# A change to a kernel

A Trainium2 kernel in raw Bass for eight cores. Each change is traced through the code before it is run; then its result is given, and at the end why.

## The inputs

From the reference program:

~~~python
kernel_name = 'mk_sandwich_d1_jaxref_1024_7ab660'
~~~

The reference program's inputs, by name, type and shape, before any split over the cores:

~~~text
L0_attn_x: float32 [8, 2048, 1024]
L0_attn_Wq: float32 [1024, 1024]
L0_attn_bq: float32 [1024]
L0_attn_Wk: float32 [1024, 1024]
L0_attn_bk: float32 [1024]
L0_attn_Wv: float32 [1024, 1024]
L0_attn_bv: float32 [1024]
L0_attn_Wo: float32 [1024, 1024]
L0_attn_bo: float32 [1024]
L0_ffn_ln1_g: float32 [1024]
L0_ffn_ln1_b: float32 [1024]
L0_ffn_ln2_g: float32 [1024]
L0_ffn_ln2_b: float32 [1024]
L0_ffn_Wq: float32 [1024, 1024]
L0_ffn_bq: float32 [1024]
L0_ffn_Wk: float32 [1024, 1024]
L0_ffn_bk: float32 [1024]
L0_ffn_Wv: float32 [1024, 1024]
L0_ffn_bv: float32 [1024]
L0_ffn_Wp: float32 [1024, 1024]
L0_ffn_bp: float32 [1024]
L0_ffn_gate_W: float32 [1024, 8]
L0_ffn_gate_b: float32 [8]
L0_ffn_exp_W1: float32 [8, 1024, 4096]
L0_ffn_exp_b1: float32 [8, 4096]
L0_ffn_exp_W2: float32 [8, 4096, 1024]
L0_ffn_exp_b2: float32 [8, 1024]
~~~

## The kernel

This version passes the check below. Parts that the changes do not touch are left out, as marked.

~~~python
import numpy as np
import ml_dtypes
from contextlib import ExitStack
import concourse.bass as bass
import concourse.mybir as mybir
from concourse.alu_op_type import AluOpType as OP
import concourse.bass_utils as bass_utils
F32 = mybir.dt.float32
BF16 = mybir.dt.bfloat16
I32 = mybir.dt.int32
AF = mybir.ActivationFunctionType
AX = mybir.AxisListType
D = 1024
T = 2048
NT = 16
NKC = 8
NPAIR = 8
NE = 8
LN_EPS = 1e-5
NEG = -1.0e9
UNIT0 = [0, 32, 96, 192]
N_UNIT = 320
CONV = [0, 1, 2, 3, 4, 5, 8, 9, 10, 11, 12, 13]
PACE = [10 * n // 3 for n in range(168)]
RING = 7
GROUPS = [("T", 0, 0, 0, 4), ("K", 0, 0, 0, 8), ("V", 0, 0, 0, 8), ("Q", 0, 0, 0, 8), ("T", 0, 1, 0, 4)]
# ... lines 27 to 42 left out
DONE = {}
# ... lines 44 to 46 left out
    DONE[_k, _a, _s] = _n
    DONE[_k, _a, _s, _i] = _n
N_GROUP = _n
BESIDE = {(0, 0): [("K", 0, 1), ("V", 0, 1), ("Q", 0, 1), ("T", 0, 2)],
# ... lines 51 to 57 left out
TAIL = [("O", 1, 3), ("T", 2, 2), ("L", 2, 2), ("T", 2, 3), ("L", 2, 3)]
COUNT = {"K": 8, "V": 8, "Q": 8, "O": 8, "T": 4, "B": 2, "L": 1}
STEPS = {"K": 8, "V": 8, "Q": 8, "O": 8, "T": 2, "B": 8, "L": 4}
H_SLOT = [[0, 1, 3, 4], [4, 2, 0, 1], [1, 1, 1, 1]]
Q_SLOT = [[2, 0, 1, 3], [3, 4, 2, 0]]
def share(a, qs, k):
    total = sum(COUNT[g[0]] * STEPS[g[0]] for g in BESIDE[a, qs])
    units = 8 * (4 * qs + 4) - 4
    return min(total, total * (k + 1) // units)
def context_step(i):
    return max(i + 2, 5 + i // 2)
NV = 39
TRASH = T
FAR = 1.0e6
def build_nc():
    nc = bass.Bass("TRN2", target_bir_lowering=False)
    def din(name, shape, dt=F32):
        return nc.dram_tensor(name, shape, dt, kind="ExternalInput").ap()
# ... lines 76 to 91 left out
    out_h = nc.dram_tensor("out", [T, D], F32, kind="ExternalOutput").ap()
    x1s_h = nc.dram_tensor("x1s", [T, D], F32, kind="Internal").ap()
    u_h = nc.dram_tensor("u_rows", [T + 128, D], F32, kind="Internal").ap()
    h2_h = nc.dram_tensor("h2_rows", [T + 128, D], BF16, kind="Internal").ap()
    web_h = nc.dram_tensor("web", [(NE - 1) * 6 * 128, 8192], BF16, kind="Internal").ap()
    wb_h = [nc.dram_tensor("wb%d" % i, [128, NKC * D], BF16, kind="Internal").ap() for i in range(5)]
    x_r = x_h.rearrange("(t p) d -> t p d", p=128)
    out_r = out_h.rearrange("(t p) d -> t p d", p=128)
    x1s_r = x1s_h.rearrange("(t p) d -> t p d", p=128)
    with ExitStack() as ctx:
        def sbt(name, shape, dt):
            return ctx.enter_context(nc.sbuf_tensor(name, shape, dt))
        def psb(name, shape, dt):
            return ctx.enter_context(nc.psum_tensor(name, shape, dt))
        def sem(name):
            return ctx.enter_context(nc.semaphore(name))
        identb = sbt("IDB", [128, 128], BF16)[:]
        MASK = sbt("MASK", [128, 128], BF16)
        PPB = sbt("PPB", [128, 80], F32)
        GWSB = sbt("GWSB", [128, 64], BF16)
        GB = sbt("GB", [128, 8], F32)
        LG = sbt("LG", [128, 128], F32)
        ST = sbt("ST", [128, 48], F32)
        XM = sbt("XM", [128, 16], F32)
        XR2 = sbt("XR2", [128, 32], F32)
        att_ctx = ExitStack()
        def sba(name, shape, dt):
            return att_ctx.enter_context(nc.sbuf_tensor(name, shape, dt))
        KT = sba("KT", [128, 16384], BF16)
        VT = sba("VT", [128, 16384], BF16)
        WS = [None, None, None]
        for i in (0, 2, 1):
            WS[i] = sba("WS%d" % i, [128, 8192], BF16)
        SL = [sba("SL%d" % i, [128, 4096], BF16) for i in range(5)]
        PR = [sba("PR%d" % i, [128, 1024], BF16) for i in range(RING)]
        Z = [sba("Z%d" % i, [128, 4096], BF16) for i in range(2)]
        ONE = sba("ONE", [128, 64], BF16)
        RB = sba("RB", [128, 512], F32)
        BOB = sba("BOB", [128, 1024], F32)
        X = [sba("X%d" % i, [128, 1024], F32) for i in range(2)]
        Y = [sba("Y%d" % i, [128, 1024], F32) for i in range(2)]
        att_ctx.close()
        exp_ctx = ExitStack()
        def sbx(name, shape, dt):
            return exp_ctx.enter_context(nc.sbuf_tensor(name, shape, dt))
        UPP = sbx("UPP", [128, 128], BF16)
        ONES = sbx("ONES", [128, 128], BF16)
        RC = sbx("RC", [128, 480], F32)
        B1A = sbx("B1A", [128, 256], F32)
        OH = sbx("OH", [128, 256], F32)
        RW = sbx("RW", [128, 512], F32)
        MB = sbx("MB", [128, 128], BF16)
        SLI = sbx("SLI", [128, 96], I32)
        WIX = sbx("WIX", [128, NV * 6], I32)
        WJX = sbx("WJX", [128, NV * 4], I32)
        BIX = sbx("BIX", [128, NV], I32)
        VOH = sbx("VOH", [128, NV * 8], F32)
        SB = sbx("SB", [128, 192], BF16)
        IOB = sbx("IOB", [128, 192], BF16)
        WF = sbx("WF", [128, 64], F32)
        META = sbx("META", [128, 2 * NV], I32)
# ... lines 153 to 156 left out
        W1C = [W1P[c // 2][:, (c % 2) * 4096:(c % 2) * 4096 + 4096] for c in range(6)] + [w[:] for w in W1S]
        W2C = [W2P[c // 2][:, (c % 2) * 4096:(c % 2) * 4096 + 4096] for c in range(6)] + [w[:] for w in W2S]
        MID = sbx("MID", [128, 2 * 4096], BF16)
        XG = [sbx("XG%d" % i, [128, 1024], BF16) for i in range(4)]
        XT = [sbx("XT%d" % i, [128, 1024], BF16) for i in range(2)]
        YS = [sbx("YS%d" % i, [128, 1024], F32) for i in range(2)]
# ... lines 163 to 168 left out
        cS = psb("cS", [128, 512], F32)
        fb = [psb("fb%d" % i, [128, 512], F32) for i in range(2)]
        banks = [sc[0][:, 0:512], sc[0][:, 512:1024], sc[1][:, 0:512], sc[1][:, 512:1024], cV[:], cS[:], fb[0][:], fb[1][:]]
        XL = [X[tt % 2][:] if tt < 12 else SL[3 + (tt - 12) // 2][:].bitcast(F32)[:, (tt % 2) * 1024:(tt % 2) * 1024 + 1024]
              for tt in range(NT)]
        FX = [W1C[tt // 2].bitcast(F32)[:, (tt % 2) * 1024:(tt % 2) * 1024 + 1024] for tt in range(NT)]
        FU = [W2C[tt // 2].bitcast(F32)[:, (tt % 2) * 1024:(tt % 2) * 1024 + 1024] for tt in range(NT)]
        banksb = [b.bitcast(BF16) for b in banks]
# ... lines 177 to 187 left out
        EPS = ST[:, 24:25]
# ... lines 189 to 197 left out
        METAF = META[:].bitcast(F32)
        AH = [YS[0][:].bitcast(BF16), YS[1][:].bitcast(BF16)]
        HT = B2B[:].bitcast(BF16)[:, 0:32 * NV]
        BV = MID[:, 0:5 * 32 * NV]
        d_const = sem("d_const")
        d_gw = sem("d_gw")
        d_x = [sem("d_x%d" % i) for i in range(4)]
        d_ws = [sem("d_ws%d" % i) for i in range(3)]
        d_wl = [sem("d_wl%d" % i) for i in range(3)]
        d_cw = [sem("d_cw%d" % i) for i in range(5)]
        d_bob = sem("d_bob")
        d_x1s = [sem("d_x1s0"), sem("d_x1s1")]
        d_route = sem("d_route")
        d_zero = sem("d_zero")
        d_cv = [sem("d_cv0"), sem("d_cv1")]
        d_ust = [sem("d_ust0"), sem("d_ust1")]
        d_xl = [sem("d_xl%d" % i) for i in range(4)]
        d_h2 = sem("d_h2")
        d_xg = [sem("d_xg%d" % i) for i in range(4)]
        d_w1 = [sem("d_w1_%d" % i) for i in range(8)]
        d_w2 = [sem("d_w2_%d" % i) for i in range(8)]
# ... lines 219 to 226 left out
        v_z = sem("v_z")
# ... lines 228 to 230 left out
        v_x1 = sem("v_x1")
        v_u = sem("v_u")
# ... lines 233 to 243 left out
        t_f = sem("t_f")
# ... lines 245 to 249 left out
        t_h = sem("t_h")
# ... lines 251 to 256 left out
        s_gelu = sem("s_gelu")
# ... lines 258 to 260 left out
        W_K, W_V, W_Q, W_O = [0, 1], [1, 2], [2, 0], [0, 1]
        XR = [X[0], X[1], Y[0], Y[1]]
        def sp(q):
            q.dma_start(out=identb, in_=identb_h).then_inc(d_const, 16)
            for tt in range(4):
                q.dma_start(out=XR[tt][:], in_=x_r[tt]).then_inc(d_x[tt], 16)
            q.dma_start(out=PPB[:], in_=pp_h).then_inc(d_const, 16)
            q.dma_start(out=MASK[:], in_=mask_h).then_inc(d_const, 16)
            q.dma_start(out=GB[:], in_=gb_h.partition_broadcast(128)).then_inc(d_const, 16)
            for tt in range(4, NT):
                q.wait_ge(v_z, tt - 3)
                q.dma_start(out=XR[tt % 4][:], in_=x_r[tt]).then_inc(d_x[tt % 4], 16)
            q.wait_ge(v_set, 1)
            for k in range(2):
                q.dma_start(out=u_h[TRASH:TRASH + 128, k * 512:(k + 1) * 512], in_=RB[:]).then_inc(d_zero, 16)
            q.dma_start(out=h2_h[TRASH:TRASH + 128, :], in_=RB[:].bitcast(BF16)).then_inc(d_zero, 16)
            q.dma_start(out=BOB[:], in_=abo_h.partition_broadcast(128)).then_inc(d_bob, 16)
            for sl in range(2):
                q.wait_ge(v_z, 13 + sl)
                q.dma_start(out=X[sl][:], in_=x_r[sl]).then_inc(d_x[sl], 16)
            q.wait_ge(d_cw[0], 16)
            q.wait_ge(t_f, DONE["K", 0, 3])
            q.dma_start(out=WS[0][:], in_=wb_h[0]).then_inc(d_wl[0], 16)
            q.wait_ge(d_cw[1], 16)
            q.wait_ge(t_f, DONE["V", 0, 3])
            q.dma_start(out=WS[1][:], in_=wb_h[1]).then_inc(d_wl[1], 16)
            q.wait_ge(d_cw[2], 16)
            q.wait_ge(t_f, DONE["Q", 0, 3])
            q.dma_start(out=WS[2][:], in_=wb_h[2]).then_inc(d_wl[2], 16)
            for tt in range(NT):
                sl = tt % 2
                if tt == 14:
                    q.wait_ge(d_cw[3], 16)
                    q.wait_ge(t_f, DONE["O", 0, 3, 3])
                    q.dma_start(out=WS[0][:], in_=wb_h[3]).then_inc(d_wl[0], 16)
                q.wait_ge(v_x1, tt + 1)
                q.dma_start(out=x1s_r[tt], in_=X[sl][:]).then_inc(d_x1s[sl], 16)
                if 1 <= tt < NT - 1:
                    q.wait_ge(v_z, 16 + tt)
                    q.wait_ge(d_x1s[1 - sl], 16 * ((tt - 1) // 2 + 1))
                    q.dma_start(out=X[1 - sl][:], in_=x_r[tt + 1]).then_inc(d_x[1 - sl], 16)
            q.wait_ge(v_f, DONE["O", 0, 3])
            q.dma_start(out=BOB[:], in_=fbp_h.partition_broadcast(128)).then_inc(d_bob, 16)
            for sl in range(2):
                q.wait_ge(v_z, 31 + sl)
                q.wait_ge(d_x1s[sl], 16 * 8)
                q.dma_start(out=X[sl][:], in_=x1s_r[sl]).then_inc(d_x[sl], 16)
            q.wait_ge(d_cw[4], 16)
            q.wait_ge(t_f, DONE["K", 1, 3])
            q.dma_start(out=WS[1][:], in_=wb_h[4]).then_inc(d_wl[1], 16)
            for tt in range(NT):
                sl = tt % 2
                if tt == 13:
                    q.wait_ge(t_c, 2 * N_UNIT)
                    q.dma_start(out=UPP[:], in_=upper_h).then_inc(d_route, 16)
                    q.dma_start(out=RC[:], in_=rc_h).then_inc(d_route, 16)
                    q.dma_start(out=B1A[:], in_=eb1_h).then_inc(d_route, 16)
                if tt == 8:
                    for k in range(4):
                        q.wait_ge(t_f, DONE["O", 1, k // 2])
                        q.dma_start(out=XL[12 + k], in_=x1s_r[12 + k]).then_inc(d_xl[k], 16)
                q.wait_ge(v_u, tt + 1)
                q.dma_start(out=u_h[tt * 128:(tt + 1) * 128, :], in_=XL[tt]).then_inc(d_ust[sl], 16)
                if 1 <= tt < 11:
                    q.wait_ge(v_z, 32 + tt)
                    q.wait_ge(d_ust[1 - sl], 16 * ((tt - 1) // 2 + 1))
                    q.dma_start(out=X[1 - sl][:], in_=x1s_r[tt + 1]).then_inc(d_x[1 - sl], 16)
                q.wait_ge(v_z, 33 + tt)
                q.dma_start(out=h2_h[tt * 128:(tt + 1) * 128, :],
                            in_=Z[(tt // 4) % 2][:, (tt % 4) * 1024:(tt % 4 + 1) * 1024]).then_inc(d_h2, 16)
            q.wait_ge(t_h, NV * 32)
            for tt in range(NT):
                q.dma_start(out=FX[tt], in_=x1s_r[tt]).then_inc(d_fx, 16)
            q.wait_ge(t_y, NV * 8)
            q.wait_ge(d_add, 16 * NV)
            for tt in range(NT):
                q.dma_start(out=FU[tt], in_=u_h[tt * 128:(tt + 1) * 128, :]).then_inc(d_fu[tt], 16)
            for tt in range(NT):
                q.wait_ge(v_out, tt + 1)
                q.dma_start(out=out_r[tt], in_=FX[tt]).then_inc(d_out, 16)
            q.wait_ge(d_out, 16 * NT)
        def pool(g):
            for tt in range(4):
                g.wait_ge(d_x[tt], 16)
            g.dma_start(out=wslot(0), in_=wsrc(aW["k"])).then_inc(d_ws[0], 16)
            g.dma_start(out=wslot(1), in_=wsrc(aW["v"])).then_inc(d_ws[1], 16)
# ... lines 347 to 371 left out
            def load_first(w_h, chunk, signal, c):
                for h in range(2):
                    g.dma_start(out=chunk[:, h * 2048:(h + 1) * 2048],
                                in_=w_h[c * 256:(c + 1) * 256, :].rearrange("(p h) x -> h p x", h=2)[h]).then_inc(signal, 16)
            def load_pair(v, j, pair, signal):
                at = v * 6 + j
                g.indirect_dma_start(out=pair[:], out_offset=None, in_=web_h,
                                     in_offset=bass.IndirectOffsetOnAxis(ap=WIX[:, at:at + 1], axis=0),
                                     bounds_check=last_row, oob_is_err=False).then_inc(signal, 16)
            def load_f32(v, w_h, c, chunk, signal):
                for h in range(2):
                    at = v * 4 + 2 * (c - 6) + h
                    g.indirect_dma_start(out=chunk[:, h * 2048:(h + 1) * 2048], out_offset=None, in_=w_h,
                                         in_offset=bass.IndirectOffsetOnAxis(ap=WJX[:, at:at + 1], axis=0),
                                         bounds_check=last_f32, oob_is_err=False).then_inc(signal, 16)
            def load_w1(v, c):
                if c == 0 and v <= 7:
                    for k in range(2):
                        g.wait_ge(d_cv[k], 16 * 12 * v)
                if c < 6:
                    g.wait_ge(t_h, (v - 1) * 32 + 4 * c + 8)
                    load_pair(v, c // 2, W1P[c // 2], d_w1[c])
                else:
                    g.wait_ge(t_h, (v - 1) * 32 + 4 * c + 4)
                    load_f32(v, w1_h, c, W1C[c], d_w1[c])
            def load_w2(v, c):
                if c < 6:
                    g.wait_ge(t_y, (v - 1) * 8 + c + 2)
                    load_pair(v, 3 + c // 2, W2P[c // 2], d_w2[c])
                else:
                    g.wait_ge(t_y, (v - 1) * 8 + c + 1)
                    load_f32(v, w2_h, c, W2C[c], d_w2[c])
            def load_b2(v):
                if v >= 1:
                    g.wait_ge(v_y, 2 * v)
                g.indirect_dma_start(out=B2B[:], out_offset=None, in_=eb2_h,
                                     in_offset=bass.IndirectOffsetOnAxis(ap=BIX[:, v:v + 1], axis=0),
                                     bounds_check=last_expert, oob_is_err=False).then_inc(d_b2, 16)
            def gather_x(v):
                if v >= 4:
                    g.wait_ge(t_xt, v - 3)
                g.indirect_dma_start(out=XG[v % 4][:], out_offset=None, in_=h2_h,
                                     in_offset=bass.IndirectOffsetOnAxis(ap=META[:, 2 * v:2 * v + 1], axis=0),
                                     bounds_check=last_token, oob_is_err=False).then_inc(d_xg[v % 4], 16)
            def add_out(v):
                g.wait_ge(v_ys, v + 1)
                if v >= 1:
                    g.wait_ge(d_add, 16 * v)
                g.indirect_dma_start(out=u_h, out_offset=bass.IndirectOffsetOnAxis(ap=META[:, 2 * v:2 * v + 1], axis=0),
                                     in_=YS[v % 2][:], in_offset=None, compute_op=OP.add).then_inc(d_add, 16)
            g.wait_ge(t_c, 2 * N_UNIT)
            g.wait_ge(t_f, DONE["Q", 1, 3])
            for c in range(8):
                if c >= 1:
                    at = c - 1
                    g.wait_ge(d_w1[at if at >= 6 else at // 2 * 2], 64 if at < 6 and at % 2 == 1 else 32)
                load_first(w1_h, W1C[c], d_w1[c if c >= 6 else c // 2 * 2], c)
            g.wait_ge(v_meta, 1)
            g.wait_ge(v_ix, 1)
            g.wait_ge(t_f, N_GROUP)
            g.wait_ge(v_f, N_GROUP)
            for sl in range(2):
                g.wait_ge(d_ust[sl], 16 * 8)
            g.wait_ge(d_h2, 16 * NT)
            g.wait_ge(d_zero, 48)
            for v in range(3):
                gather_x(v)
# ... lines 439 to 455 left out
        def pe(t):
            count = [0]
            def bank():
                g = count[0]
                if g >= 2:
                    t.wait_ge(v_f, g - 1)
                return g % 2
            def closed(i):
                count[0] += 1
                i.then_inc(t_f, 1)
# ... lines 466 to 510 left out
            def bias_row(a):
                t.wait_ge(d_wl[a], 16 * (a + 1))
                t.wait_ge(v_bv, a + 1)
                for ds in range(2):
                    b = bank()
                    for kc in range(NKC):
                        i = t.matmul(out=fb[b][:], lhsT=bvw[:, kc * 128:(kc + 1) * 128],
                                     rhs=WS[W_O[a]][:, kc * 1024 + ds * 512:kc * 1024 + ds * 512 + 512],
                                     start=(kc == 0), stop=(kc == 7))
                        if kc == 7:
                            closed(i)
                        yield
            def logits(s):
                t.wait_ge(d_gw, 16)
                t.wait_ge(v_f, DONE["T", 2, s])
                b = bank()
                for i4 in range(4):
                    for kc in range(NKC):
                        i = t.matmul(out=fb[b][:, i4 * 8:(i4 + 1) * 8],
                                     lhsT=SL[H_SLOT[2][s]][:, kc * 512 + i4 * 128:kc * 512 + i4 * 128 + 128],
                                     rhs=GWSB[:, kc * 8:(kc + 1) * 8], start=(kc == 0), stop=(kc == 7))
                    if i4 == 3:
                        closed(i)
                    yield
            def work(kind, a, s, first=0, n=None):
                if kind == "T":
                    return turn(a, s)
                if kind == "B":
                    return bias_row(a)
                if kind == "L":
                    return logits(s)
                return project(kind, a, s, first, COUNT[kind] if n is None else n)
# ... lines 543 to 623 left out
            def transpose_x(v):
                t.wait_ge(d_xg[v % 4], 16 * (v // 4 + 1))
                if v >= 1:
                    t.wait_ge(s_gelu, (v - 1) * 32 + 29)
                for kc in range(NKC):
                    i = t.transpose(out=banksb[0][:, kc * 128:(kc + 1) * 128], in_=XG[v % 4][:, kc * 128:(kc + 1) * 128],
                                    identity=identb)
                i.then_inc(t_xt, 1)
            def landed(signals, c, v):
                if c >= 6:
                    t.wait_ge(signals[c], 32 * (v + 1))
                elif c % 2 == 0:
                    t.wait_ge(signals[c], 16 * (v + 4))
            transpose_x(0)
            for v in range(NV):
                for hc in range(32):
                    c = hc // 4
                    if hc % 4 == 0:
                        landed(d_w1, c, v)
                    if hc == 0:
                        t.wait_ge(v_xt, v + 1)
                    if hc >= 4:
                        t.wait_ge(s_gelu, v * 32 + hc - 3)
                    elif hc >= 1 and v >= 1:
                        t.wait_ge(s_gelu, (v - 1) * 32 + 29 + hc)
                    for kc in range(NKC):
                        i = t.matmul(out=banks[hc % 4][:, 0:128], lhsT=W1C[c][:, kc * 512 + (hc % 4) * 128:kc * 512 + (hc % 4) * 128 + 128],
                                     rhs=XT[v % 2][:, kc * 128:(kc + 1) * 128], start=(kc == 0), stop=(kc == NKC - 1))
                    i.then_inc(t_h, 1)
                if v + 1 < NV:
                    transpose_x(v + 1)
# ... lines 655 to 658 left out
                for hc in range(32):
                    c = hc // 4
                    if hc % 4 == 0:
                        landed(d_w2, c, v)
                    t.wait_ge(s_gelu, v * 32 + hc + 1)
                    for ds in range(2):
                        i = t.matmul(out=banks[4 + (v % 2) * 2 + ds], lhsT=MID[:, (v % 2) * 4096 + hc * 128:(v % 2) * 4096 + hc * 128 + 128],
# ... lines 666 to 670 left out
        def dve(v):
# ... lines 672 to 675 left out
            def mine(i):
                own[0] += 1
                return i.then_inc(v_own, 1)
            def stats(src, half):
                if half == 0:
                    v.wait_ge(v_own, own[0])
                mine(v.bn_stats(out=bnsc[:, half * 6:half * 6 + 6], in_=src[:, half * 512:(half + 1) * 512]))
            def deviation(second=None):
# ... lines 684 to 689 left out
                else:
# ... lines 691 to 694 left out
                    v.tensor_scalar(out=vw[:, 1:2], in0=mv[n % 2][:, 1:2], scalar1=1.0 + LN_EPS, scalar2=LN_EPS * LN_EPS,
                                    op0=OP.mult, op1=OP.add).then_inc(v_var, 1)
                asked.append([here[0], here[0], second])
            def answered():
                n = len(asked)
                asked[n - 1][1] = here[0]
                v.wait_ge(v_var, n)
                v.wait_ge(s_rd, n)
                return mv[(n - 1) % 2][:, 0:1], rd[(n - 1) % 2]
            def normal(src, m, rr):
                n = tiles[0]
                slab = n // 4
                if slab >= 2 and n % 4 == 0:
                    a, s = (slab - 2) // 4, (slab - 2) % 4
                    v.wait_ge(t_f, DONE["T", a, s])
                    if slab >= 10:
                        v.wait_ge(d_h2, 16 * 4 * (slab - 9))
                v.wait_ge(v_own, own[0])
                v.tensor_scalar(out=Z[slab % 2][:, (n % 4) * 1024:(n % 4 + 1) * 1024], in0=src, scalar1=m, scalar2=rr,
                                op0=OP.subtract, op1=OP.mult).then_inc(v_z, 1)
                tiles[0] += 1
            def rows():
                for tt in range(NT):
                    x = XR[tt % 4]
                    v.wait_ge(d_x[tt % 4], 16 * (tt // 4 + 1))
                    stats(x, 0)
                    yield
# ... lines 722 to 727 left out
                    normal(x[:], *answered())
                    yield
                for tt in range(NT):
                    x, y = X[tt % 2], Y[tt % 2]
                    v.wait_ge(v_f, count[0])
                    stats(y, 0)
                    yield
# ... lines 735 to 740 left out
                    m, r = answered()
                    mine(v.tensor_scalar(out=y[:], in0=y[:], scalar1=m, scalar2=r, op0=OP.subtract, op1=OP.mult))
                    yield
                    v.wait_ge(d_x[tt % 2], 16 * (4 + tt // 2 + 1))
                    v.wait_ge(v_own, own[0])
                    v.tensor_tensor(out=x[:], in0=y[:], in1=x[:], op=OP.add).then_inc(v_x1, 1)
                    tiles[2] += 1
                    yield
                    v.wait_ge(v_x1, tt + 1)
                    stats(x, 0)
                    yield
# ... lines 752 to 755 left out
                    yield
                    yield
                    answered()
                    normal(x[:], XM[:, tt:tt + 1], XR2[:, 2 * tt + 1:2 * tt + 2])
                    v.wait_ge(v_z, tiles[0])
                    mine(v.scalar_tensor_tensor(out=XM[:, tt:tt + 1], in0=XM[:, tt:tt + 1], scalar=-1.0,
                                                in1=XR2[:, 2 * tt:2 * tt + 1], op0=OP.mult, op1=OP.mult))
                    yield
                for tt in range(NT):
                    x, y = XL[tt], Y[tt % 2]
                    if tt < 12:
                        v.wait_ge(d_x[tt % 2], 16 * (12 + tt // 2 + 1))
                    else:
                        v.wait_ge(d_xl[tt - 12], 16)
                    v.wait_ge(v_f, count[0])
                    v.scalar_tensor_tensor(out=x[:], in0=x[:], scalar=XR2[:, 2 * tt:2 * tt + 1], in1=y[:],
                                           op0=OP.mult, op1=OP.add).then_inc(v_u, 1)
                    tiles[2] += 1
                    yield
                    v.wait_ge(v_u, tt + 1)
                    stats(x, 0)
                    yield
# ... lines 778 to 780 left out
                    yield
                    yield
                    yield
                    normal(x[:], *answered())
                    yield
            norms = rows()
            at = [0, 0]
            def advance(k):
                for _ in range(k):
                    tt = at[0]
                    if tt >= 48 or (tt >= 16 and at[1] == 0 and tiles[1] <= tt - 16):
                        return
                    next(norms)
                    at[1] += 1
                    if at[1] == (6 if tt < 16 else 13 if tt < 32 else 7):
                        at[0], at[1] = tt + 1, 0
            def need_normal(n):
                while tiles[0] < n:
                    before = tuple(at)
                    advance(1)
                    assert tuple(at) != before
            def need_rows(n):
                while tiles[2] < n:
                    before = tuple(at)
                    advance(1)
                    assert tuple(at) != before
            def evict(kind, a, s, first, n):
                hs, qsl = SL[H_SLOT[min(a, 2)][s]], SL[Q_SLOT[min(a, 1)][s]]
                if kind == "T":
                    need_normal(16 * a + 4 * s + 4)
                if kind == "B":
                    mine(v.tensor_copy(out=bvw.rearrange("p (c j) -> p c j", j=128),
                                       in_=bv[a].unsqueeze(2).broadcast_to([128, 8, 128])))
                    v.wait_ge(v_own, own[0])
                    v.tensor_copy(out=spare, in_=bv[a][:, 0:1]).then_inc(v_bv, 1)
                for c in range(first, first + n):
# ... lines 817 to 820 left out
                    if kind == "O":
                        tile = a * 16 + 4 * s + c // 2
                        if c % 2 == 0:
                            need_rows(tile - 1)
                            if 2 <= tile < 18:
                                v.wait_ge(v_x1, tile - 1)
                            if tile >= 18:
                                v.wait_ge(v_u, tile - 17)
                        y = Y[tile % 2][:, (c % 2) * 512:(c % 2) * 512 + 512]
                        bo = BOB[:, (c % 2) * 512:(c % 2) * 512 + 512]
# ... lines 831 to 865 left out
            def work(kind, a, s, first=0, n=None):
                return evict(kind, a, s, first, COUNT[kind] if n is None else n)
            def divide(a, qs, p):
                pair = a * 32 + qs * 8 + p
                v.wait_ge(s_rs, pair + 1)
                v.tensor_tensor(out=SL[Q_SLOT[a][qs]][:, p * 512:(p + 1) * 512], in0=cV[:], in1=RB[:], op=OP.mult).then_inc(v_c, 1)
# ... lines 872 to 911 left out
            def cube(x):
                return x.rearrange("p (t e) -> p t e", e=8)
# ... lines 914 to 924 left out
            def choose(logits, top, hot):
                mine(v.reduce_max(out=top, in_=logits, axis=AX.X))
                v.wait_ge(v_own, own[0])
                mine(v.tensor_tensor(out=wk, in0=logits, in1=over(top), op=OP.is_equal))
                v.wait_ge(v_own, own[0])
                mine(v.scalar_tensor_tensor(out=wk, in0=wk, scalar=-16.0, in1=each(iota8), op0=OP.mult, op1=OP.add))
                v.wait_ge(v_own, own[0])
                mine(v.tensor_reduce(out=km, in_=wk, axis=AX.X, op=OP.min))
                v.wait_ge(v_own, own[0])
                mine(v.tensor_tensor(out=hot, in0=wk, in1=over(km), op=OP.is_equal))
                v.wait_ge(v_own, own[0])
# ... lines 936 to 974 left out
            mine(v.tensor_scalar(out=SLI[:, 64:96], in0=SLI[:, 0:32], scalar1=7, scalar2=None, op0=OP.logical_shift_right))
            v.wait_ge(v_own, own[0])
            mine(v.tensor_copy(out=SB[:, 0:64], in_=SLI[:, 32:96]))
            for sl in range(2):
                v.wait_ge(d_ust[sl], 16 * 8)
            v.wait_ge(d_h2, 16 * NT)
            v.wait_ge(v_own, own[0])
            for k in range(2):
                mine(v.tensor_tensor(out=AH[k].rearrange("p (j q) -> p j q", q=128),
# ... lines 984 to 1045 left out
            def first_bias(n):
                b1t = B1T[:].rearrange("p (h e) -> p h e", e=8)
                if n >= 1:
                    v.wait_ge(v_b1, n)
                mine(v.tensor_tensor(out=b1t, in0=B1A[:].rearrange("p (h e) -> p h e", e=8),
                                     in1=VOH[:, n * 8:(n + 1) * 8].unsqueeze(1).broadcast_to([128, 32, 8]), op=OP.mult))
                v.wait_ge(v_own, own[0])
                if n >= 2:
                    v.wait_ge(s_gelu, (n - 1) * 32)
                v.reduce_sum(out=B1V[n % 2][:], in_=b1t, axis=AX.X).then_inc(v_b1, 1)
            def tokens(n):
                v.wait_ge(t_xt, n + 1)
                if n >= 2:
                    v.wait_ge(t_h, (n - 1) * 32)
                for kc in range(NKC):
                    i = v.tensor_scalar(out=XT[n % 2][:, kc * 128:(kc + 1) * 128], in0=banksb[0][:, kc * 128:(kc + 1) * 128],
                                        scalar1=ln_g[1][:, kc:kc + 1], scalar2=ln_b[1][:, kc:kc + 1], op0=OP.mult, op1=OP.add)
                i.then_inc(v_xt, 1)
# ... lines 1064 to 1096 left out
        def act(s):
            own = [0]
            def mine(i):
                own[0] += 1
                return i.then_inc(s_own, 1)
# ... lines 1102 to 1120 left out
            def invert(a, qs, p):
                pair = a * 32 + qs * 8 + p
                s.wait_ge(t_c, a * N_UNIT + UNIT0[qs] + (p + 1) * (4 * qs + 4))
                if pair >= 1:
                    s.wait_ge(v_c, pair)
                else:
                    s.wait_ge(d_zero, 48)
                mine(s.activation(out=RB[:], in_=cS[:], func=AF.Ln))
                s.wait_ge(s_own, own[0])
                s.activation(out=RB[:], in_=RB[:], func=AF.Exp, scale=-1.0).then_inc(s_rs, 1)
            s.wait_ge(v_set, 3)
            answer(-1)
            for a in range(2):
                late = []
                for qs in range(4):
                    nkt = 4 * qs + 4
                    for p in range(NPAIR):
                        for kt in range(nkt):
# ... lines 1139 to 1143 left out
                            s.activation(out=PR[u % RING][:].rearrange("p (h c) -> p h c", h=2)[:, :, j * 128:512],
                                         in_=sc[u % 2][:].rearrange("p (h c) -> p h c", h=2)[:, :, j * 128:512],
                                         func=AF.Exp).then_inc(s_exp, 1)
                            if kt == nkt - 1:
                                late.append((UNIT0[qs] + p * nkt + context_step(kt), qs, p))
# ... lines 1149 to 1158 left out
            s.wait_ge(s_own, own[0])
            s.activation(out=RW[:, 336:352], in_=RW[:, 496:512], func=AF.Exp, scale=-1.0).then_inc(s_gate, 1)
            for n in range(NV):
                s.wait_ge(v_b1, n + 1)
                for hc in range(32):
                    s.wait_ge(t_h, n * 32 + hc + 1)
                    if n >= 2 and hc == 0:
                        s.wait_ge(t_y, (n - 1) * 8)
                    s.activation(out=MID[:, (n % 2) * 4096 + hc * 128:(n % 2) * 4096 + hc * 128 + 128], in_=banks[hc % 4][:, 0:128], func=AF.Gelu,
                                 bias=B1V[n % 2][:, hc:hc + 1]).then_inc(s_gelu, 1)
            s.wait_ge(d_fx, 16 * NT)
            for tt in range(NT):
                s.wait_ge(v_fin, tt + 1)
# ... lines 1172 to 1176 left out
                s.wait_ge(s_own, own[0])
                s.activation(out=FX[tt], in_=FX[tt], func=AF.Identity, bias=RW[:, 96 + tt:97 + tt]).then_inc(s_fin, 1)
        block = ctx.enter_context(nc.Block())
        @block.tensor
        def _(eng):
            pe(eng)
        @block.vector
        def _(eng):
            dve(eng)
        @block.scalar
        def _(eng):
            act(eng)
        @block.gpsimd
        def _(eng):
            pool(eng)
        @block.sync
        def _(eng):
            sp(eng)
    return nc
_NC_CACHE = None
def kernel(**inputs):
    global _NC_CACHE
    if _NC_CACHE is None:
        _NC_CACHE = build_nc()
# ... lines 1201 to 1245 left out
~~~

## The check

Each version is built for the chip and then run in the instruction-level simulator with its race detector on. The run must end, and the outputs must be finite and agree with the reference within bounds. A version can fail by a data race, a semaphore race, a deadlock, NaN or inf, wrong values, a read of memory that it has not written, or a refusal by the build. The simulator fills memory that was never written with NaN and refuses most reads of bytes that still belong to an earlier tile.

## Change 1, to the kernel above

~~~diff
--- before.py
+++ after.py
@@ -60,6 +60,10 @@
 STEPS = {"K": 8, "V": 8, "Q": 8, "O": 8, "T": 2, "B": 8, "L": 4}
 H_SLOT = [[0, 1, 3, 4], [4, 2, 0, 1], [1, 1, 1, 1]]
 Q_SLOT = [[2, 0, 1, 3], [3, 4, 2, 0]]
+ROOM = [["X0", "X1", "W0", "W1", "W2", "W3", "X0", "X1", "W0", "W1", "X0", "X1", "S0", "S1", "S2", "S3"],
+        ["X0", "X1", "V0", "V1", "V2", "V3", "W0", "W1", "W2", "W3", "X0", "X1", "S0", "S1", "S2", "S3"]]
+def turns(a, tt):
+    return sum(r == ROOM[a][tt] for r in ([] if a == 0 else ROOM[0]) + ROOM[a][:tt + 1])
 def share(a, qs, k):
     total = sum(COUNT[g[0]] * STEPS[g[0]] for g in BESIDE[a, qs])
     units = 8 * (4 * qs + 4) - 4
@@ -169,8 +173,14 @@
         cS = psb("cS", [128, 512], F32)
         fb = [psb("fb%d" % i, [128, 512], F32) for i in range(2)]
         banks = [sc[0][:, 0:512], sc[0][:, 512:1024], sc[1][:, 0:512], sc[1][:, 512:1024], cV[:], cS[:], fb[0][:], fb[1][:]]
-        XL = [X[tt % 2][:] if tt < 12 else SL[3 + (tt - 12) // 2][:].bitcast(F32)[:, (tt % 2) * 1024:(tt % 2) * 1024 + 1024]
-              for tt in range(NT)]
+        part = lambda w, i: w[:].bitcast(F32)[:, i * 1024:(i + 1) * 1024]
+        room = [{"X0": X[0][:], "X1": X[1][:]}, {"X0": X[0][:], "X1": X[1][:]}]
+        for k in range(4):
+            for a in range(2):
+                room[a]["W%d" % k] = part(WS[2], k)
+                room[a]["V%d" % k] = part(WS[0], k)
+                room[a]["S%d" % k] = part(SL[3 * a + k // 2], k % 2)
+        XA = [[room[a][r] for r in ROOM[a]] for a in range(2)]
         FX = [W1C[tt // 2].bitcast(F32)[:, (tt % 2) * 1024:(tt % 2) * 1024 + 1024] for tt in range(NT)]
         FU = [W2C[tt // 2].bitcast(F32)[:, (tt % 2) * 1024:(tt % 2) * 1024 + 1024] for tt in range(NT)]
         banksb = [b.bitcast(BF16) for b in banks]
@@ -206,12 +216,12 @@
         d_wl = [sem("d_wl%d" % i) for i in range(3)]
         d_cw = [sem("d_cw%d" % i) for i in range(5)]
         d_bob = sem("d_bob")
-        d_x1s = [sem("d_x1s0"), sem("d_x1s1")]
+        rooms = ["X0", "X1"] + [r + str(k) for r in "VWS" for k in range(4)]
+        d_in = {r: sem("d_in" + r) for r in rooms}
+        d_back = {r: sem("d_back" + r) for r in rooms}
         d_route = sem("d_route")
         d_zero = sem("d_zero")
         d_cv = [sem("d_cv0"), sem("d_cv1")]
-        d_ust = [sem("d_ust0"), sem("d_ust1")]
-        d_xl = [sem("d_xl%d" % i) for i in range(4)]
         d_h2 = sem("d_h2")
         d_xg = [sem("d_xg%d" % i) for i in range(4)]
         d_w1 = [sem("d_w1_%d" % i) for i in range(8)]
@@ -275,56 +285,77 @@
                 q.dma_start(out=u_h[TRASH:TRASH + 128, k * 512:(k + 1) * 512], in_=RB[:]).then_inc(d_zero, 16)
             q.dma_start(out=h2_h[TRASH:TRASH + 128, :], in_=RB[:].bitcast(BF16)).then_inc(d_zero, 16)
             q.dma_start(out=BOB[:], in_=abo_h.partition_broadcast(128)).then_inc(d_bob, 16)
-            for sl in range(2):
-                q.wait_ge(v_z, 13 + sl)
-                q.dma_start(out=X[sl][:], in_=x_r[sl]).then_inc(d_x[sl], 16)
+            def bring(a, tt):
+                r = ROOM[a][tt]
+                n = turns(a, tt)
+                if n >= 2:
+                    q.wait_ge(d_back[r], 16 * (n - 1))
+                q.dma_start(out=XA[a][tt], in_=(x_r if a == 0 else x1s_r)[tt]).then_inc(d_in[r], 16)
+            for tt in range(2):
+                q.wait_ge(v_z, 13 + tt)
+                bring(0, tt)
             q.wait_ge(d_cw[0], 16)
             q.wait_ge(t_f, DONE["K", 0, 3])
             q.dma_start(out=WS[0][:], in_=wb_h[0]).then_inc(d_wl[0], 16)
+            q.wait_ge(t_f, DONE["Q", 0, 3])
+            for tt in range(2, 6):
+                bring(0, tt)
             q.wait_ge(d_cw[1], 16)
             q.wait_ge(t_f, DONE["V", 0, 3])
             q.dma_start(out=WS[1][:], in_=wb_h[1]).then_inc(d_wl[1], 16)
-            q.wait_ge(d_cw[2], 16)
-            q.wait_ge(t_f, DONE["Q", 0, 3])
-            q.dma_start(out=WS[2][:], in_=wb_h[2]).then_inc(d_wl[2], 16)
             for tt in range(NT):
-                sl = tt % 2
                 if tt == 14:
                     q.wait_ge(d_cw[3], 16)
                     q.wait_ge(t_f, DONE["O", 0, 3, 3])
                     q.dma_start(out=WS[0][:], in_=wb_h[3]).then_inc(d_wl[0], 16)
                 q.wait_ge(v_x1, tt + 1)
-                q.dma_start(out=x1s_r[tt], in_=X[sl][:]).then_inc(d_x1s[sl], 16)
-                if 1 <= tt < NT - 1:
-                    q.wait_ge(v_z, 16 + tt)
-                    q.wait_ge(d_x1s[1 - sl], 16 * ((tt - 1) // 2 + 1))
-                    q.dma_start(out=X[1 - sl][:], in_=x_r[tt + 1]).then_inc(d_x[1 - sl], 16)
+                q.dma_start(out=x1s_r[tt], in_=XA[0][tt]).then_inc(d_back[ROOM[0][tt]], 16)
+                if tt in (3, 4, 5, 6):
+                    q.wait_ge(v_z, 16 + tt - 2)
+                    bring(0, tt + 3)
+                if tt in (8, 9):
+                    q.wait_ge(v_z, 16 + tt - 1)
+                    bring(0, tt + 2)
+                    q.wait_ge(t_f, DONE["O", 0, 1])
+                    bring(0, tt + 4)
+                if tt == 11:
+                    q.wait_ge(v_z, 16 + 10)
+                    for k in range(4):
+                        q.wait_ge(d_back["W%d" % k], 32 if k < 2 else 16)
+                    q.wait_ge(d_cw[2], 16)
+                    q.dma_start(out=WS[2][:], in_=wb_h[2]).then_inc(d_wl[2], 16)
+                    q.wait_ge(t_f, DONE["O", 0, 2])
+                    bring(0, 14)
+                    bring(0, 15)
             q.wait_ge(v_f, DONE["O", 0, 3])
             q.dma_start(out=BOB[:], in_=fbp_h.partition_broadcast(128)).then_inc(d_bob, 16)
-            for sl in range(2):
-                q.wait_ge(v_z, 31 + sl)
-                q.wait_ge(d_x1s[sl], 16 * 8)
-                q.dma_start(out=X[sl][:], in_=x1s_r[sl]).then_inc(d_x[sl], 16)
+            for tt in range(NT):
+                q.wait_ge(d_back[ROOM[0][tt]], 16 * turns(0, tt))
+            q.wait_ge(v_z, 32)
+            for tt in range(2):
+                bring(1, tt)
             q.wait_ge(d_cw[4], 16)
             q.wait_ge(t_f, DONE["K", 1, 3])
             q.dma_start(out=WS[1][:], in_=wb_h[4]).then_inc(d_wl[1], 16)
+            q.wait_ge(t_f, DONE["V", 1, 3])
+            q.wait_ge(t_f, DONE["Q", 1, 3])
+            for tt in range(2, 10):
+                bring(1, tt)
             for tt in range(NT):
-                sl = tt % 2
                 if tt == 13:
                     q.wait_ge(t_c, 2 * N_UNIT)
                     q.dma_start(out=UPP[:], in_=upper_h).then_inc(d_route, 16)
                     q.dma_start(out=RC[:], in_=rc_h).then_inc(d_route, 16)
                     q.dma_start(out=B1A[:], in_=eb1_h).then_inc(d_route, 16)
+                q.wait_ge(v_u, tt + 1)
+                q.dma_start(out=u_h[tt * 128:(tt + 1) * 128, :], in_=XA[1][tt]).then_inc(d_back[ROOM[1][tt]], 16)
+                if tt in (3, 4):
+                    q.wait_ge(v_z, 33 + tt - 3)
+                    bring(1, tt + 7)
                 if tt == 8:
                     for k in range(4):
                         q.wait_ge(t_f, DONE["O", 1, k // 2])
-                        q.dma_start(out=XL[12 + k], in_=x1s_r[12 + k]).then_inc(d_xl[k], 16)
-                q.wait_ge(v_u, tt + 1)
-                q.dma_start(out=u_h[tt * 128:(tt + 1) * 128, :], in_=XL[tt]).then_inc(d_ust[sl], 16)
-                if 1 <= tt < 11:
-                    q.wait_ge(v_z, 32 + tt)
-                    q.wait_ge(d_ust[1 - sl], 16 * ((tt - 1) // 2 + 1))
-                    q.dma_start(out=X[1 - sl][:], in_=x1s_r[tt + 1]).then_inc(d_x[1 - sl], 16)
+                        bring(1, 12 + k)
                 q.wait_ge(v_z, 33 + tt)
                 q.dma_start(out=h2_h[tt * 128:(tt + 1) * 128, :],
                             in_=Z[(tt // 4) % 2][:, (tt % 4) * 1024:(tt % 4 + 1) * 1024]).then_inc(d_h2, 16)
@@ -421,6 +452,9 @@
                                      in_=YS[v % 2][:], in_offset=None, compute_op=OP.add).then_inc(d_add, 16)
             g.wait_ge(t_c, 2 * N_UNIT)
             g.wait_ge(t_f, DONE["Q", 1, 3])
+            for k in range(4):
+                g.wait_ge(d_back["V%d" % k], 16)
+                g.wait_ge(d_back["W%d" % k], 48 if k < 2 else 32)
             for c in range(8):
                 if c >= 1:
                     at = c - 1
@@ -430,8 +464,8 @@
             g.wait_ge(v_ix, 1)
             g.wait_ge(t_f, N_GROUP)
             g.wait_ge(v_f, N_GROUP)
-            for sl in range(2):
-                g.wait_ge(d_ust[sl], 16 * 8)
+            for tt in range(NT):
+                g.wait_ge(d_back[ROOM[1][tt]], 16 * turns(1, tt))
             g.wait_ge(d_h2, 16 * NT)
             g.wait_ge(d_zero, 48)
             for v in range(3):
@@ -624,7 +658,7 @@
             def transpose_x(v):
                 t.wait_ge(d_xg[v % 4], 16 * (v // 4 + 1))
                 if v >= 1:
-                    t.wait_ge(s_gelu, (v - 1) * 32 + 29)
+                    t.wait_ge(s_gelu, (v - 1) * 32 + 20)
                 for kc in range(NKC):
                     i = t.transpose(out=banksb[0][:, kc * 128:(kc + 1) * 128], in_=XG[v % 4][:, kc * 128:(kc + 1) * 128],
                                     identity=identb)
@@ -642,12 +676,12 @@
                         landed(d_w1, c, v)
                     if hc == 0:
                         t.wait_ge(v_xt, v + 1)
-                    if hc >= 4:
-                        t.wait_ge(s_gelu, v * 32 + hc - 3)
-                    elif hc >= 1 and v >= 1:
-                        t.wait_ge(s_gelu, (v - 1) * 32 + 29 + hc)
+                    if hc % 4 == 0 and hc >= 16:
+                        t.wait_ge(s_gelu, v * 32 + hc - 12)
+                    elif hc % 4 == 0 and v >= 1:
+                        t.wait_ge(s_gelu, (v - 1) * 32 + hc + 20)
                     for kc in range(NKC):
-                        i = t.matmul(out=banks[hc % 4][:, 0:128], lhsT=W1C[c][:, kc * 512 + (hc % 4) * 128:kc * 512 + (hc % 4) * 128 + 128],
+                        i = t.matmul(out=banks[c % 4][:, (hc % 4) * 128:(hc % 4) * 128 + 128], lhsT=W1C[c][:, kc * 512 + (hc % 4) * 128:kc * 512 + (hc % 4) * 128 + 128],
                                      rhs=XT[v % 2][:, kc * 128:(kc + 1) * 128], start=(kc == 0), stop=(kc == NKC - 1))
                     i.then_inc(t_h, 1)
                 if v + 1 < NV:
@@ -728,7 +762,7 @@
                     normal(x[:], *answered())
                     yield
                 for tt in range(NT):
-                    x, y = X[tt % 2], Y[tt % 2]
+                    x, y = XA[0][tt], Y[tt % 2]
                     v.wait_ge(v_f, count[0])
                     stats(y, 0)
                     yield
@@ -741,9 +775,9 @@
                     m, r = answered()
                     mine(v.tensor_scalar(out=y[:], in0=y[:], scalar1=m, scalar2=r, op0=OP.subtract, op1=OP.mult))
                     yield
-                    v.wait_ge(d_x[tt % 2], 16 * (4 + tt // 2 + 1))
+                    v.wait_ge(d_in[ROOM[0][tt]], 16 * turns(0, tt))
                     v.wait_ge(v_own, own[0])
-                    v.tensor_tensor(out=x[:], in0=y[:], in1=x[:], op=OP.add).then_inc(v_x1, 1)
+                    v.tensor_tensor(out=x, in0=y[:], in1=x, op=OP.add).then_inc(v_x1, 1)
                     tiles[2] += 1
                     yield
                     v.wait_ge(v_x1, tt + 1)
@@ -756,19 +790,16 @@
                     yield
                     yield
                     answered()
-                    normal(x[:], XM[:, tt:tt + 1], XR2[:, 2 * tt + 1:2 * tt + 2])
+                    normal(x, XM[:, tt:tt + 1], XR2[:, 2 * tt + 1:2 * tt + 2])
                     v.wait_ge(v_z, tiles[0])
                     mine(v.scalar_tensor_tensor(out=XM[:, tt:tt + 1], in0=XM[:, tt:tt + 1], scalar=-1.0,
                                                 in1=XR2[:, 2 * tt:2 * tt + 1], op0=OP.mult, op1=OP.mult))
                     yield
                 for tt in range(NT):
-                    x, y = XL[tt], Y[tt % 2]
-                    if tt < 12:
-                        v.wait_ge(d_x[tt % 2], 16 * (12 + tt // 2 + 1))
-                    else:
-                        v.wait_ge(d_xl[tt - 12], 16)
+                    x, y = XA[1][tt], Y[tt % 2]
+                    v.wait_ge(d_in[ROOM[1][tt]], 16 * turns(1, tt))
                     v.wait_ge(v_f, count[0])
-                    v.scalar_tensor_tensor(out=x[:], in0=x[:], scalar=XR2[:, 2 * tt:2 * tt + 1], in1=y[:],
+                    v.scalar_tensor_tensor(out=x, in0=x, scalar=XR2[:, 2 * tt:2 * tt + 1], in1=y[:],
                                            op0=OP.mult, op1=OP.add).then_inc(v_u, 1)
                     tiles[2] += 1
                     yield
@@ -781,7 +812,7 @@
                     yield
                     yield
                     yield
-                    normal(x[:], *answered())
+                    normal(x, *answered())
                     yield
             norms = rows()
             at = [0, 0]
@@ -808,6 +839,10 @@
                 hs, qsl = SL[H_SLOT[min(a, 2)][s]], SL[Q_SLOT[min(a, 1)][s]]
                 if kind == "T":
                     need_normal(16 * a + 4 * s + 4)
+                if kind == "T" and a == 1 and s >= 2:
+                    need_normal(26 + 2 * s)
+                    for k in range(2):
+                        v.wait_ge(d_back[ROOM[0][8 + 2 * s + k]], 16 * turns(0, 8 + 2 * s + k))
                 if kind == "B":
                     mine(v.tensor_copy(out=bvw.rearrange("p (c j) -> p c j", j=128),
                                        in_=bv[a].unsqueeze(2).broadcast_to([128, 8, 128])))
@@ -975,8 +1010,8 @@
             mine(v.tensor_scalar(out=SLI[:, 64:96], in0=SLI[:, 0:32], scalar1=7, scalar2=None, op0=OP.logical_shift_right))
             v.wait_ge(v_own, own[0])
             mine(v.tensor_copy(out=SB[:, 0:64], in_=SLI[:, 32:96]))
-            for sl in range(2):
-                v.wait_ge(d_ust[sl], 16 * 8)
+            for tt in range(NT):
+                v.wait_ge(d_back[ROOM[1][tt]], 16 * turns(1, tt))
             v.wait_ge(d_h2, 16 * NT)
             v.wait_ge(v_own, own[0])
             for k in range(2):
@@ -1164,7 +1199,7 @@
                     s.wait_ge(t_h, n * 32 + hc + 1)
                     if n >= 2 and hc == 0:
                         s.wait_ge(t_y, (n - 1) * 8)
-                    s.activation(out=MID[:, (n % 2) * 4096 + hc * 128:(n % 2) * 4096 + hc * 128 + 128], in_=banks[hc % 4][:, 0:128], func=AF.Gelu,
+                    s.activation(out=MID[:, (n % 2) * 4096 + hc * 128:(n % 2) * 4096 + hc * 128 + 128], in_=banks[hc // 4 % 4][:, (hc % 4) * 128:(hc % 4) * 128 + 128], func=AF.Gelu,
                                  bias=B1V[n % 2][:, hc:hc + 1]).then_inc(s_gelu, 1)
             s.wait_ge(d_fx, 16 * NT)
             for tt in range(NT):
~~~

### Trace

1. The hunks in order:
 - `ROOM` and `turns` add named row buffers and a count of uses of each.
 - `XA` replaces `XL`: X0/X1, quarters of WS[2] (W), quarters of WS[0] (V), and halves of SL (S).
 - `d_in` and `d_back`, one per room, replace `d_x1s`, `d_ust`, `d_xl` and the later uses of `d_x`.
 - `sp` gains `bring`. Its loads are regrouped, and the WS[2] load moves to tt == 11.
 - `pool` waits on `d_back` before the W1 chunks and before the gathers.
 - `transpose_x` waits for 20 in place of 29.
 - The first expert matmul puts four hc into one bank, `banks[c % 4]` at column `(hc % 4) * 128`, and waits on `s_gelu` only at hc % 4 == 0.
 - `rows` uses `XA`, `d_in` and bare APs.
 - `evict` adds waits for "T" with a == 1 and s >= 2.
 - The routing code waits on `d_back`.
 - The Gelu reads `banks[hc // 4 % 4]` at column `(hc % 4) * 128`.

2. Shapes. WS is 8192 BF16, so 4096 F32: four parts of 1024 fit. SL is 4096 BF16, so 2048 F32: two parts fit. For a = 0 the S rooms are `SL[3 * a + k // 2]`, that is SL0 and SL1; for a = 1 they are SL3 and SL4. No SBUF is added. Semaphores grow by 28 − 8 = 20; the full list is not visible.

3. Can a row overwrite live data at a = 0? X0 takes row 0 after `v_z` 13, and phase-one tile 12 was X0's last user. WS[2] takes rows 2 to 5 after `DONE["Q", 0, 3]`, and Q at a = 0 uses WS[2]. Row 6 (X0, turn 2) waits `v_z` 17 and d_backX0 16, so tile 0 is normalised and stored. Rows 8 and 9 (W0, W1) wait `v_z` 19 and 20, the normals of tiles 2 and 3. Row 10 waits `v_z` 23, tile 6. Rows 12 and 13 enter SL0, which is Q_SLOT[0][1], after `DONE["O", 0, 1]`. Rows 14 and 15 enter SL1, Q_SLOT[0][2], after `DONE["O", 0, 2]`. These orders hold.

4. Is the WS[2] reload safe? At tt == 11 it waits `v_z` 26 (tile 9, the last W row) and d_back of W0, W1 at 32 and W2, W3 at 16. W0 holds rows 2 and 8, which gives 32; W2 holds only row 4, which gives 16. The counts agree. Whether PE asks for V at a = 1 before this point is decided by the group order in `GROUPS`, whose other entries are left out.

5. H slots for a = 1: s = 2 is SL0 and s = 3 is SL1. The new lines call `need_normal(26 + 2 * s)`, 30 and 32, and wait the stores of rows 12, 13 and 14, 15. These are exactly the rows that live there. `need_normal` has an assert that would fire if "O" 0 3 came after "T" 1 2; that order is left out.

6. Rows at a = 1. `bring(1, 0)` has turns 4 (rows 0, 6, 10, then this), so it waits 48. Before it every row of a = 0 has its `d_back` awaited, so x1s is complete before it is read. V rooms in WS[0] and W rooms in WS[2] follow `DONE["V", 1, 3]` and `DONE["Q", 1, 3]`; W_V[1] is 2 and W_Q[1] is 0. Row 10 has turns 5, waits 64, and `v_z` 33 closes tile 0's read. Rows 12 to 15 go to SL3 and SL4 after O 1 0 and O 1 1, whose Q slots those are.

7. Do the loads feed the vector engine soon enough? At a = 0, row 6 is issued after `v_x1` 4, row 8 after 6, row 10 after 9, row 11 after 10, row 14 after 12: always below the row needing it. At a = 1, row 10 follows `v_u` 4 and row 12 follows `v_u` 9. No cycle appears within the printed lines. Each room has one transfer in flight per semaphore, so a wait cannot be met by another load.

8. Pool counts: V rooms have one use, 16. W0 and W1 have 2 + 1, so 48; W2 and W3 have 1 + 1, so 32. The removed `d_ust` waits in pool and routing are replaced by every room's last count. These close.

9. Are reused banks free in the expert phase? Bank 0 holds hc 0–3 and 16–19. `transpose_x(v + 1)` waits v·32 + 20, so hc 19 of v is read. At v >= 1, hc 4 waits (v−1)·32 + 24, covering hc 20–23 of bank 1; hc 12 waits +32. At hc = 16 the wait is v·32 + 4, covering hc 0–3. Reuse is guarded.

10. Can `start=(kc == 0)` for hc 1 spoil hc 0 in the same bank? The flag clears bits over the bank and not data, and hc 0's group is already complete. `logits` packs four groups into one bank too. The values survive.

11. What orders the read of hc 0 against the write of hc 1? PE: hc 0 ends with `i.then_inc(t_h, 1)`, giving t_h = v·32 + 1. It then issues hc 1, 2 and 3 into the same `banks[c % 4]`, with no wait since hc % 4 is not 0. ACT: `s.wait_ge(t_h, n * 32 + hc + 1)`, unchanged, passes at n·32 + 1 for hc = 0, and the Gelu reads columns 0:128 of `banks[0]`. PE is meanwhile writing columns 128:256 of that bank on all 128 partitions.

12. Does any wait separate them? For v = 0, hc 1 has only its queue position behind hc 0. ACT's `s_gelu` count 1 is not awaited by PE until hc = 16. In the middle, v = 5, hc = 9: bank 2, PE writes 128:256 while ACT may read 0:128 after t_h 169. Only hc % 4 == 3 has no following write in its bank.

13. Is a different column enough? The Trainium skill's PSUM page says no: two engines on one bank × quadrant collide even on disjoint columns; a TensorE write against a ScalarE read raises PSUM_COLLISION and mostly returns wrong data, and the guard must be by bank. The old code rotated `banks[hc % 4]` per hc and waited on `s_gelu` before each reuse, so PE was always in another bank. The change removes that separation but keeps ACT's per-hc wait.

14. Weighing. The row rooms check out as far as the lines reach, with residual doubt on the hidden schedule (steps 4 and 5). The expert hidden layer has PE writes and ACT reads of one bank, unordered, in every pass. Byte ranges are disjoint, so a detector that looks only at bytes would let it through; one that looks at banks reports it. The forecast is a PSUM bank conflict at the first expert tile.

Verdict before the run: it fails with a data race (chance of passing: 36 in 100).

### Result

The version failed with a semaphore race.

~~~text
SemaphoreRace: DVE (I-25229) waits for semaphore $150 d_h2 >= 64, which can be met by SP (I-33800) (incremented it to 16), SP (I-33804) (incremented it to 32), SP (I-33808) (incremented it to 48), SP (I-33815) (incremented it to 64) and also by SP (I-33800) (incremented it to 16), SP (I-33826) (incremented it to 96), SP (I-33830) (incremented it to 112), SP (I-33834) (incremented it to 128): on hardware the wait may pass after either.
~~~

## Trying a fix

DVE's wait `d_h2 >= 64` is in `normal` at slab 10 (row 8, a = 1) and counts SP's h2 stores of rows 0 to 3. Stores 5, 6 and 7 (96, 112, 128) may run ahead of 1 to 3. Formerly row 8's load followed `d_ust` waits and earlier h2 stores, so `d_x` likely ordered the counted stores before DVE's wait. Now `for tt in range(2, 10):` brings rows 8 and 9 before any h2 store. A repair can order uncounted increments after the counted ones: SP waits for 64 before h2 store 4, and for 128 before store 8, covering slab 11 too. Steps 11 to 13 hold separately: ACT reads a PSUM bank that PE still writes. ACT should wait for the fourth hc.

~~~diff
--- before.py
+++ after.py
@@ -358,4 +358,6 @@
                         bring(1, 12 + k)
                 q.wait_ge(v_z, 33 + tt)
+                if tt in (4, 8):
+                    q.wait_ge(d_h2, 16 * tt)
                 q.dma_start(out=h2_h[tt * 128:(tt + 1) * 128, :],
                             in_=Z[(tt // 4) % 2][:, (tt % 4) * 1024:(tt % 4 + 1) * 1024]).then_inc(d_h2, 16)
@@ -1197,5 +1199,5 @@
                 s.wait_ge(v_b1, n + 1)
                 for hc in range(32):
-                    s.wait_ge(t_h, n * 32 + hc + 1)
+                    s.wait_ge(t_h, n * 32 + hc // 4 * 4 + 4)
                     if n >= 2 and hc == 0:
                         s.wait_ge(t_y, (n - 1) * 8)
~~~

Stores from row 4 on now follow counts 1 to 4, and those from row 8 follow all eight, so neither DVE wait can be met by a later store. SP waits only for stores already issued, so no cycle arises. The ACT wait asks for four matmul groups that PE issues without needing their Gelus; PE's bank reuse waits still fit. The main risk is another fault hidden in the row schedule, whose order rests on left-out lines. Chance of passing: 69 in 100.

The patched version passed the check.

The run confirms that the semaphore race is gone, though the patched version was not run on a chip. It cures the fault: SP lets h2 stores 0 to 3 land before store 4, and 4 to 7 before store 8. It gives up the overlap of stores across those two points, u stores and loads behind them included. No run tested the ACT hunk alone. That `d_x` ordered the old wait was offered only as likely.

## Why change 1 failed

A wait on a cumulative semaphore is sound when each uncounted increment is ordered after the wait or after the counted ones. `normal` needs the stores that read Z[0] finished before row 8 overwrites it. In the kernel before the change, row 8 was loaded at tt == 7 behind `d_ust[1 - sl]`, the u store of row 6, queued after h2 stores 0 to 5. On each DMA engine a store's semaphore write lands after that engine's earlier writes, and these stores all cover 128 partitions. So that wait put the four counted stores before row 8's load, and `d_x` carried the order to DVE. Change 1 issues the loads of rows 8 and 9 before the first h2 store, so `d_in` carries no such order.

A chip could be harmed: the Trainium skill's DMA page says transfers in flight that share a semaphore can fill a count before an earlier one has landed. Z[0] could then be overwritten under an unfinished store.

The trace in hindsight. Step 8 stopped short. Its sentence on the removed `d_ust` waits in pool and routing is true, but it left out the removed wait `q.wait_ge(d_ust[1 - sl], 16 * ((tt - 1) // 2 + 1))` in the `sp` loop, and did not ask what else it ordered. Step 7 tested room semaphores for one transfer in flight; `d_h2` was visited by no step. Counting the h2 stores issuable at `v_z` 40 gives eight against a wait for four.

Steps 11 to 13 are sound by the PSUM page. In the patched version ACT waits for `n * 32 + hc // 4 * 4 + 4`, the whole bank's four groups, so that fault is absent. The failing run does not show whether this check would have reported it. Step 14 ranked it as the first failure, and the forecast of a data race followed from that. Step 14 also left doubt on the row rooms only for the hidden schedule, while the fault came from their new loads in printed lines.

To carry over. When a change prefetches loads and so drops a wait from a store loop, count for every cumulative DMA semaphore in that loop which increments can be in flight at each intermediate wait. Each one that the wait does not count must be ordered after the wait or after the increments that it does count, unless the waiting engine is already ordered after the counted ones, as DVE was through `d_x` before the change.
